# A change to a kernel

A Trainium2 kernel in Tile for eight cores. Each change is traced through the code before it is run; then its result is given, and at the end why.

## The inputs

From the reference program:

~~~python
kernel_name = 'mk_vit_tower_cls_d1_tok_img768_r4_b27b77'
~~~

The reference program's inputs, by name, type and shape, before any split over the cores:

~~~text
x: bfloat16 [64, 3, 224, 224]
cls_tok: bfloat16 [1, 1, 192]
L0_tok_W_proj: bfloat16 [192, 768]
L0_tok_b_proj: bfloat16 [192]
L0_attn_wq: bfloat16 [4, 192, 192]
L0_attn_wk: bfloat16 [4, 192, 192]
L0_attn_wv: bfloat16 [4, 192, 192]
L0_attn_wo: bfloat16 [4, 192, 192]
L0_attn_w_gate: bfloat16 [192, 768]
L0_attn_w_up: bfloat16 [192, 768]
L0_ffn_gate_w: bfloat16 [192, 4]
L0_ffn_gate_b: bfloat16 [4]
L0_ffn_gate_center: bfloat16 [4]
L0_ffn_w1: bfloat16 [4, 192, 768]
L0_ffn_b1: bfloat16 [4, 768]
L0_ffn_w2: bfloat16 [4, 768, 192]
L0_ffn_b2: bfloat16 [4, 192]
~~~

## The kernel

This version passes the check below.

~~~python
import numpy as np
import ml_dtypes
import concourse.bass as bass
from concourse import mybir
BF = mybir.dt.bfloat16
FH = mybir.dt.float16
F32 = mybir.dt.float32
AF = mybir.ActivationFunctionType
AL = mybir.AluOpType
AX = mybir.AxisListType
NB = 7
WID = [96, 96, 96, 96, 70, 38, 6]
WQ = [95, 95, 95, 95, 69, 37, 5]
LIM = 102400.0
OFF = [0, 96, 192, 288, 384, 454, 492]
PW = 498
S = 197
def input_shard_spec():
    return {"x": (("core_a", "core_b", "hbm"), None, None, None)}
def _consts():
    bf = ml_dtypes.bfloat16
    ident = np.eye(128, dtype=bf)
    mask = np.zeros((128, PW), dtype=np.float32)
    irep = np.zeros((128, 128), dtype=np.float32)
    for p in range(128):
        jj = p % 64
        if jj >= 32:
            continue
        irep[p, jj::32] = 1
        mask[p, :] = -30000.0
        for j in range(NB):
            for r in range(WID[j]):
                k, q = 32 * j + jj, 32 * j + r
                if k < S and q < S and 0 <= q - k < 64:
                    mask[p, OFF[j] + r] = 0
    hm = np.zeros((128, 4), dtype=np.float32)
    for p in range(128):
        hm[p, (p // 16) % 4] = 1
    od = np.zeros((128, 3, 64), dtype=np.float32)
    for p in range(128):
        for v in range(3):
            for c in range(64):
                if c % 4 == p // 32 and (c // 4 == v or c >= 12):
                    od[p, v, c] = 1
    ex = np.zeros((128, 6, 64), dtype=np.float32)
    for i in range(6):
        for c in range(64):
            ex[64 * (i % 2) + 4 * (i // 2) + c // 16, i, c] = 1
    p_, c_ = np.arange(128), np.arange(32)
    osum = (p_[:, None] // 16 == c_[None, :] % 8).astype(bf)
    hm8 = (p_[:, None] // 16 == np.arange(8)[None, :]).astype(np.float32)
    qi = 128 * np.arange(2)[None, :, None] + p_[:, None, None]
    dk = qi - np.arange(S)[None, None, :]
    mq = np.where((dk >= 0) & (dk < 64), 0.0, -1e30).astype(np.float32)
    return ident, mask.astype(np.float16), irep.astype(np.float16), hm, od.astype(bf), ex.astype(bf), osum, hm8, mq
def kernel(tc, ins, outs):
    nc = tc.nc
    out = outs[0]
    ident_d, mask_d, irep_d, hm_d, od_d, ex_d, os_d, hm8_d, mq_d = [nc.inline_tensor(a, name=f"cst{i}") for i, a in enumerate(_consts())]
    PSUM = bass.MemoryType.PSUM
    with tc.tile_pool(name="per", bufs=1) as per:
        identb = per.tile([128, 128], BF, name="identb")
        ident = per.tile([128, 128], FH, name="ident")
        identf = per.tile([128, 128], F32, name="identf")
        nc.sync.dma_start(out=identb[:], in_=ident_d[:, :])
        nc.vector.tensor_copy(ident[:], identb[:])
        nc.vector.tensor_copy(identf[:], identb[:])
        h = per.tile([128, 8, 2, 192], BF, name="h")
        h2 = per.tile([128, 8, 2, 192], F32, name="h2")
        x2T = per.tile([96, 2, 8, S], FH, name="x2T")
        nhalf = per.tile([128, 2], F32, name="nhalf")
        nc.vector.memset(nhalf[:], -0.5)
        epst = per.tile([128, 1], F32, name="epst")
        nc.vector.memset(epst[:], 1e-5)
        NT = [128, S - 128]
        def layernorm(sp, src, n2, dst):
            st = sp.tile([128, 2, 6], F32, name="st", bufs=3)
            mv = sp.tile([128, 2, 2], F32, name="mv", bufs=3)
            ve = sp.tile([128, 2], F32, name="ve", bufs=3)
            rs = sp.tile([128, 2], F32, name="rs", bufs=3)
            for tt in range(2):
                n = NT[tt]
                nc.vector.bn_stats(st[:n, tt], src(tt))
                nc.vector.bn_aggr(mv[:n, tt], st[:n, tt])
                nc.vector.tensor_scalar(ve[:n, tt : tt + 1], mv[:n, tt, 1:2], 1e-5, None, AL.add)
                nc.gpsimd.tensor_tensor(rs[:n, tt : tt + 1], ve[:n, tt : tt + 1], nhalf[:n, tt : tt + 1], AL.pow)
            for tt in range(2):
                n = NT[tt]
                nc.vector.tensor_scalar(dst(tt), src(tt), mv[:n, tt, 0:1], rs[:n, tt : tt + 1], AL.subtract, AL.mult)
        with tc.tile_pool(name="at", bufs=1) as at, \
                tc.tile_pool(name="ps_s", bufs=3, space=PSUM) as ps_s, \
                tc.tile_pool(name="ps_o", bufs=1, space=PSUM) as ps_o, \
                tc.tile_pool(name="ps_w", bufs=3, space=PSUM) as ps_w:
            pool = [None]
            wkc = tc.tile_pool(name="wk", bufs=2)
            wk = pool[0] = wkc.__enter__()
            wp = at.tile([96, 2, 768], BF, name="wp")
            nc.sync.dma_start(out=wp[:], in_=ins["L0_tok_W_proj"][:, :].rearrange("(m p) k -> p m k", p=96))
            X = at.tile([128, 4, 14, 224], BF, name="X")
            x = ins["x"]
            for b4 in range(4):
                for hf in range(2):
                    for c in range(3):
                        eng = [nc.sync, nc.scalar][(hf * 3 + c) % 2]
                        eng.dma_start(out=X[64 * hf + 16 * c : 64 * hf + 16 * c + 16, b4],
                                      in_=x[4 * hf + b4, c].rearrange("(hp ph) w -> ph hp w", ph=16))
            bp = at.tile([96, 2], BF, name="bp")
            nc.gpsimd.dma_start(out=bp[:], in_=ins["L0_tok_b_proj"][:].rearrange("(m p) -> p m", p=96))
            cls = at.tile([96, 2], BF, name="cls")
            nc.gpsimd.dma_start(out=cls[:], in_=ins["cls_tok"][0, 0].rearrange("(m p) -> p m", p=96))
            irep = at.tile([128, 128], FH, name="irep")
            nc.gpsimd.dma_start(out=irep[:], in_=irep_d[:, :])
            mask = at.tile([128, PW], FH, name="mask")
            nc.gpsimd.dma_start(out=mask[:], in_=mask_d[:, :])
            hm = at.tile([128, 4], F32, name="hm")
            nc.gpsimd.dma_start(out=hm[:], in_=hm_d[:, :])
            od = at.tile([128, 3, 64], BF, name="od")
            nc.gpsimd.dma_start(out=od[:], in_=od_d[:, :, :])
            ex = at.tile([128, 6, 64], BF, name="ex")
            nc.gpsimd.dma_start(out=ex[:], in_=ex_d[:, :, :])
            osum = at.tile([128, 32], BF, name="osum")
            nc.gpsimd.dma_start(out=osum[:], in_=os_d[:, :])
            one96 = at.tile([96, 128], BF, name="one96")
            nc.vector.memset(one96[:], 1.0)
            scl = at.tile([128, 8], F32, name="scl")
            raw = {}
            for nm in ("wq", "wk", "wv", "wo"):
                raw[nm] = at.tile([96, 8, 192], BF, name="r" + nm)
                nc.gpsimd.dma_start(out=raw[nm][:], in_=ins["L0_attn_" + nm][:, :, :].rearrange("e (m p) c -> p (e m) c", p=96))
            for nm in ("w_gate", "w_up"):
                raw[nm] = at.tile([96, 2, 768], BF, name="r" + nm)
                nc.gpsimd.dma_start(out=raw[nm][:], in_=ins["L0_attn_" + nm][:, :].rearrange("(m p) k -> p m k", p=96))
            Wt = at.tile([128, 16, 192], BF, name="Wt")
            for m in range(2):
                for q in range(2):
                    pt = ps_w.tile([128, 8, 96], BF, name="pt", tag="w")
                    for pw in range(8):
                        nc.tensor.transpose(pt[0:48, pw, :], wp[:, m, (8 * q + pw) :: 16], identb[0:96, 0:96])
                    nc.vector.tensor_copy(Wt[0:48, 8 * q : 8 * q + 8, 96 * m : 96 * m + 96], pt[0:48])
            nc.sync.dma_start(out=Wt[64:112], in_=Wt[0:48])
            WT = {}
            def prep_qkv():
                for nm in ("wq", "wk", "wv"):
                    WT[nm] = at.tile([96, 2, 768], BF, name="T" + nm)
                    for kk in range(2):
                        pt = ps_w.tile([128, 8, 96], BF, name="pt", tag="w")
                        for em in range(8):
                            nc.tensor.transpose(pt[0:96, em, :], raw[nm][:, em, 96 * kk : 96 * kk + 96], identb[0:96, 0:96])
                        nc.scalar.copy(WT[nm][:, kk, :], pt[0:96].rearrange("p a b -> p (a b)"))
            G = at.tile([128, 6, 384], FH, name="G")
            def prep_g():
                wguT = at.tile([96, 8, 384], BF, name="wguT")
                for gi, nm in enumerate(("w_gate", "w_up")):
                    for m in range(2):
                        pt = ps_w.tile([128, 8, 96], BF, name="pt", tag="w")
                        for ek in range(8):
                            nc.tensor.transpose(pt[0:96, ek, :], raw[nm][:, m, 96 * ek : 96 * ek + 96], identb[0:96, 0:96])
                        nc.vector.tensor_copy(wguT[:, :, gi * 192 + m * 96 : gi * 192 + m * 96 + 96], pt[0:96])
                for i in range(6):
                    pg = ps_w.tile([128, 384], F32, name="pg", tag="w")
                    for hf in range(2):
                        gx = 2 * i + hf
                        e, gg = gx // 3, gx % 3
                        for kk in range(2):
                            nc.tensor.matmul(pg[64 * hf : 64 * hf + 64, :], raw["wo"][:, e * 2 + kk, gg * 64 : gg * 64 + 64],
                                             wguT[:, e * 2 + kk, :], start=kk == 0, stop=kk == 1)
                    nc.vector.tensor_copy(G[:, i, 0:192], pg[:, 0:192])
                    nc.vector.tensor_scalar(G[:, i, 192:384], pg[:, 192:384], 0.5, None, AL.mult)
            prep_qkv()
            xT = at.tile([96, 2, 8, 224], FH, name="xT")
            nc.gpsimd.memset(xT[:, :, :, S:224], 0.0)
            vbds = []
            for z in range(2):
                v_ = at.tile([128, NB, 12, 64], FH, name=f"vbd{z}")
                nc.gpsimd.memset(v_[:], 0.0)
                vbds.append(v_)
            def tok_steps(b4):
                pss = []
                def mm(m):
                    if m == 0:
                        pss.extend(ps_w.tile([96, 2, 196], F32, name="pk", tag="w") for _ in range(2))
                    for pw in range(16):
                        for hf in range(2):
                            nc.tensor.matmul(
                                pss[hf][:, m, :].rearrange("p (a b) -> p a b", b=14),
                                Wt[64 * hf : 64 * hf + 48, pw, 96 * m : 96 * m + 96],
                                X[64 * hf : 64 * hf + 48, b4].rearrange("p hp (wp pw) -> p hp wp pw", pw=16)[:, :, :, pw],
                                start=pw == 0, stop=pw == 15)
                hTs = {}
                def ev(hf):
                    hT = wk.tile([96, 2, S], F32, name="hT", bufs=2)
                    nc.vector.tensor_copy(hT[:, :, 0], cls[:])
                    for m in range(2):
                        nc.scalar.activation(hT[:, m, 1:S], pss[hf][:, m, :], AF.Identity, bias=bp[:, m : m + 1])
                    hTs[hf] = hT
                xhs = {}
                def ln(hf):
                    b = b4 + 4 * hf
                    hT = hTs[hf]
                    pt = ps_w.tile([128, 2, 192], F32, name="pt2", tag="w")
                    for tt in range(2):
                        for m in range(2):
                            nc.tensor.transpose(pt[: NT[tt], tt, 96 * m : 96 * m + 96], hT[:, m, 128 * tt : 128 * tt + NT[tt]], identf[0:96, 0:96])
                    for tt in range(2):
                        nc.scalar.copy(h[: NT[tt], b, tt, :], pt[: NT[tt], tt, :])
                    xh = wk.tile([128, 2, 192], FH, name="xh", bufs=3)
                    layernorm(wk, lambda tt: pt[: NT[tt], tt, :], None, lambda tt: xh[: NT[tt], tt, :])
                    xhs[hf] = xh
                def tr(hf):
                    b = b4 + 4 * hf
                    xh = xhs[hf]
                    px = ps_w.tile([96, 2, S + 1], FH, name="px", tag="w")
                    for m in range(2):
                        for tt in range(2):
                            nc.tensor.transpose(px[:, m, 128 * tt : 128 * tt + NT[tt]], xh[: NT[tt], tt, 96 * m : 96 * m + 96], ident[: NT[tt], : NT[tt]])
                    nc.vector.tensor_copy(xT[:, :, b, 0:S], px[:, :, 0:S])
                return [lambda: mm(0), lambda: mm(1), lambda: (ev(0), ev(1)), lambda: ln(0), lambda: ln(1), lambda: tr(0), lambda: tr(1)]
            st8 = {}
            def prep_steps(b, seq):
                d = st8[b] = {}
                d["vbd"] = vbds[seq % 2]
                L = []
                def qk(nm, i2):
                    if nm not in d:
                        d[nm] = wk.tile([128, 6, 224], FH, name="t" + nm)
                    pq = ps_w.tile([128, 2, 224], F32, name="pq", tag="w")
                    for z in range(2):
                        for kk in range(2):
                            nc.tensor.matmul(pq[:, z, :], WT[nm][:, kk, 128 * (2 * i2 + z) : 128 * (2 * i2 + z) + 128], xT[:, kk, b, :],
                                             start=kk == 0, stop=kk == 1)
                    if nm == "wk":
                        nc.vector.tensor_copy(d[nm][:, 2 * i2 : 2 * i2 + 2, :], pq[:])
                    else:
                        nc.scalar.copy(d[nm][:, 2 * i2 : 2 * i2 + 2, :], pq[:])
                def kb():
                    d["kbd"] = kbd = wk.tile([128, 6 * NB, 4, 32], FH, name="kbd")
                    for hh in range(4):
                        nc.vector.tensor_scalar(kbd[:, :, hh, :], d["wk"][:].rearrange("p i (j k) -> p (i j) k", k=32), hm[:, hh : hh + 1], None, AL.mult)
                def vv(j2):
                    if "vs" not in d:
                        d["vs"] = wk.tile([128, NB, 12, 16], FH, name="vs")
                    nj = min(2, NB - 2 * j2)
                    pv = ps_w.tile([128, 2, 192], F32, name="pv", tag="w")
                    for jz in range(nj):
                        j = 2 * j2 + jz
                        for kk in range(2):
                            for hh in range(4):
                                nc.tensor.matmul(pv[32 * hh : 32 * hh + 32, jz, :].rearrange("p (g d) -> p g d", d=16), xT[:, kk, b, 32 * j : 32 * j + 32],
                                                 WT["wv"][:, kk, :].rearrange("p (g h d) -> p g h d", h=4, d=16)[:, :, hh, :],
                                                 start=kk == 0, stop=kk == 1, tile_position=(0, 32 * hh), skip_group_check=True)
                    nc.scalar.copy(d["vs"][:, 2 * j2 : 2 * j2 + nj].rearrange("p a g d -> p a (g d)"), pv[:, 0:nj, :])
                def vb():
                    for hh in range(4):
                        nc.gpsimd.tensor_copy(d["vbd"][32 * hh : 32 * hh + 32, :, :, 16 * hh : 16 * hh + 16].rearrange("p a g d -> p (a g) d"),
                                              d["vs"][32 * hh : 32 * hh + 32].rearrange("p a g d -> p (a g) d"))
                def sq(nm):
                    d["s" + nm] = sq_ = wk.tile([128, 6, 224], BF, name="sq", bufs=2)
                    nc.vector.tensor_tensor(sq_[:], d[nm][:], d[nm][:], AL.mult)
                def norm(nm):
                    pn = ps_w.tile([96, 2, 224], F32, name="pn", tag="w")
                    for i2 in range(3):
                        nc.tensor.matmul(pn[32 * i2 : 32 * i2 + 32, :, :], osum[:], d["s" + nm][:, 2 * i2 : 2 * i2 + 2, :], start=True, stop=True,
                                         tile_position=(0, 32 * i2), skip_group_check=True)
                    d["m" + nm] = mx_ = wk.tile([96, 2], F32, name="nm_" + nm)
                    nc.vector.tensor_reduce(mx_[:], pn[:], AX.X, AL.max)
                def flag():
                    pf = wk.tile([96, 2], F32, name="pf")
                    nc.vector.tensor_tensor(pf[:], d["mwk"][:], d["mwq"][:], AL.mult)
                    fb = wk.tile([96, 2], BF, name="fb")
                    nc.vector.tensor_scalar(fb[:], pf[:], LIM, None, AL.is_ge)
                    pc = ps_w.tile([128, 2], F32, name="pc", tag="w")
                    nc.tensor.matmul(pc[:], one96[:], fb[:], start=True, stop=True)
                    cn = wk.tile([128, 1], F32, name="cn")
                    nc.vector.tensor_reduce(cn[:], pc[:], AX.X, AL.add)
                    nc.vector.tensor_scalar(scl[:, b : b + 1], cn[:], 0.5, 0.25, AL.is_lt, AL.mult)
                for i2 in range(3):
                    L.append(lambda i2=i2: qk("wk", i2))
                L.append(kb)
                L.append(lambda: sq("wk"))
                for i2 in range(3):
                    L.append(lambda i2=i2: qk("wq", i2))
                L.append(lambda: sq("wq"))
                L.append(lambda: (norm("wk"), norm("wq")))
                L.append(flag)
                for j2 in range(4):
                    L.append(lambda j2=j2: vv(j2))
                L.append(vb)
                return L
            def emit_S(b, i):
                d = st8[b]
                Sp = [ps_s.tile([128, 512], F32, name="Sp") for _ in range(2)]
                for g in range(2):
                    nc.tensor.matmul(Sp[g][:, 0:PW], irep[64 * g : 64 * g + 64, :], mask[64 * g : 64 * g + 64, :], start=True, stop=False, skip_group_check=True)
                for j in range(NB):
                    for g in range(2):
                        nc.tensor.matmul(Sp[g][:, OFF[j] : OFF[j] + WID[j]], d["kbd"][64 * g : 64 * g + 64, i * NB + j, :, :],
                                         d["wq"][64 * g : 64 * g + 64, i, 32 * j : 32 * j + WID[j]], start=False, stop=True, skip_group_check=True)
                P = wk.tile([128, 2, PW], BF, name="P", bufs=6)
                for g in range(2):
                    nc.scalar.activation(P[:, g, :], Sp[g][:, 0:PW], AF.Exp, scale=scl[:, b : b + 1])
                d["P", i] = P
            def emit_PV(b, i):
                d = st8[b]
                if i == 0:
                    d["ou"] = wk.tile([128, 6, S], F32, name="ou")
                if i % 2 == 0:
                    d["ops"] = ps_o.tile([128, 2, S], F32, name="ops")
                ops, P = d["ops"], d["P", i]
                for j in range(NB):
                    for g in range(2):
                        nc.tensor.matmul(ops[64 * g : 64 * g + 64, i % 2, 32 * j : 32 * j + WQ[j]], d["vbd"][:, j, 2 * i + g, :],
                                         P[:, g, OFF[j] : OFF[j] + WQ[j]], start=j == 0, stop=j == NB - 1,
                                         tile_position=(0, 64 * g), skip_group_check=True)
                if i % 2 == 1:
                    nc.scalar.copy(d["ou"][:, i - 1 : i + 1, :], ops[:])
            def emit_D(b, i):
                d = st8[b]
                if i == 1:
                    d["D"] = ps_o.tile([128, 2, S], F32, name="Dps")
                for j in range(NB):
                    for ii in (i - 1, i):
                        hb = 64 * (ii % 2)
                        nc.tensor.matmul(d["D"][hb : hb + 64, :, 32 * j : 32 * j + WQ[j]], od[:, ii // 2, :], d["P", ii][:, :, OFF[j] : OFF[j] + WQ[j]],
                                         start=(ii < 2 and j == 0), stop=(ii >= 4 and j == NB - 1), tile_position=(0, hb), skip_group_check=True)
                if i == 5:
                    rf = wk.tile([128, 2, S], F32, name="rf", bufs=1)
                    nc.vector.reciprocal(rf[:], d["D"][:])
                    d["rb"] = rb = wk.tile([128, 2, S], BF, name="rb")
                    nc.gpsimd.tensor_copy(rb[:], rf[:])
            def tail_steps(b, d, hs, h2s, x2s):
                L = []
                def pr(i2):
                    if i2 == 0:
                        d["oT"] = pool[0].tile([128, 6, S], FH, name="oT")
                    p_ = ps_w.tile([128, 2, S], F32, name="pr", tag="w")
                    for z in range(2):
                        for g in range(2):
                            nc.tensor.matmul(p_[64 * g : 64 * g + 64, z, :], ex[:, 2 * i2 + z, :], d["rb"][:, g, :], start=True, stop=True,
                                             tile_position=(0, 64 * g), skip_group_check=True)
                    nc.vector.tensor_tensor(d["oT"][:, 2 * i2 : 2 * i2 + 2, :], d["ou"][:, 2 * i2 : 2 * i2 + 2, :], p_[:], AL.mult)
                def gu(tt):
                    n = NT[tt]
                    pg = ps_w.tile([128, 384], F32, name="pgu", tag="w")
                    for i in range(6):
                        nc.tensor.matmul(pg[:n, :], d["oT"][:, i, 128 * tt : 128 * tt + n], G[:, i, :], start=i == 0, stop=i == 5)
                    th = pool[0].tile([128, 192], F32, name="th")
                    nc.scalar.activation(th[:n], pg[:n, 0:192], AF.Tanh, scale=0.5)
                    sg = pool[0].tile([128, 192], F32, name="sg")
                    nc.vector.scalar_tensor_tensor(sg[:n], th[:n], 1.0, pg[:n, 0:192], AL.add, AL.mult)
                    nc.vector.tensor_tensor(sg[:n], sg[:n], pg[:n, 192:384], AL.mult)
                    nc.gpsimd.tensor_tensor(h2s(tt), sg[:n], hs(tt), AL.add)
                def ln():
                    d["xh"] = pool[0].tile([128, 2, 192], FH, name="xh", bufs=3)
                    layernorm(pool[0], h2s, None, lambda tt: d["xh"][: NT[tt], tt, :])
                def tr():
                    xh = d["xh"]
                    px = ps_w.tile([96, 2, S + 1], FH, name="px", tag="w")
                    for m in range(2):
                        for tt in range(2):
                            nc.tensor.transpose(px[:, m, 128 * tt : 128 * tt + NT[tt]], xh[: NT[tt], tt, 96 * m : 96 * m + 96], ident[: NT[tt], : NT[tt]])
                    nc.scalar.copy(x2s, px[:, :, 0:S])
                for i2 in range(3):
                    L.append(lambda i2=i2: pr(i2))
                L.append(lambda: gu(0))
                L.append(lambda: gu(1))
                L.append(ln)
                L.append(lambda: None)
                L.append(tr)
                return L
            def tails(b):
                return tail_steps(b, st8[b], lambda tt: h[: NT[tt], b, tt, :], lambda tt: h2[: NT[tt], b, tt, :], x2T[:, :, b, :])
            order = [0, 4, 1, 5, 2, 6, 3, 7]
            plan = {}
            def at_unit(u, f):
                plan.setdefault(u, []).append(f)
            for p_ in range(4):
                t_ = tok_steps(p_)
                for du, k_ in zip((-12, -11, -11, -10, -10, -8, -8), range(7)):
                    at_unit(12 * p_ + du, t_[k_])
            for s in range(8):
                f = prep_steps(order[s], s)
                for du, k_ in zip((-7, -7, -6, -6, -6, -6, -5, -5, -5, -3, -2, -4, -4, -3, -3, -2), range(16)):
                    at_unit(6 * s + du, f[k_])
                f = tails(order[s])
                for du, k_ in zip((10, 10, 10, 11, 12, 12, 12, 15), range(8)):
                    at_unit(6 * s + du, f[k_])
            at_unit(-6, prep_g)
            for u in range(-12, 58):
                if 0 <= u < 48:
                    emit_S(order[u // 6], u % 6)
                if 0 <= u - 1 < 48:
                    emit_PV(order[(u - 1) // 6], (u - 1) % 6)
                if 0 <= u - 2 < 48 and (u - 2) % 2 == 1:
                    emit_D(order[(u - 2) // 6], (u - 2) % 6)
                for f in plan.get(u, ()):
                    f()
            wkc.__exit__(None, None, None)
            with tc.tile_pool(name="fb", bufs=2) as fb:
                pool[0] = fb
                fl = at.tile([128, 2], F32, name="fl")
                nc.vector.tensor_reduce(fl[:, 0:1], scl[:], AX.X, AL.min)
                nc.vector.tensor_scalar(fl[:, 1:2], fl[:, 0:1], 0.1, None, AL.is_lt)
                fli = at.tile([128, 1], mybir.dt.int32, name="fli")
                nc.vector.tensor_copy(fli[:], fl[:, 1:2])
                rv = nc.values_load(fli[0:1, 0:1], min_val=0, max_val=1)
                with tc.If(rv > 0):
                    hm8 = fb.tile([128, 8], F32, name="hm8", bufs=1)
                    nc.sync.dma_start(out=hm8[:], in_=hm8_d[:, :])
                    mq = fb.tile([128, 2, S], F32, name="mq", bufs=1)
                    nc.sync.dma_start(out=mq[:], in_=mq_d[:, :, :])
                    vz = fb.tile([128, 2, 8, 128], FH, name="vz", bufs=1)
                    nc.vector.memset(vz[:], 0.0)
                    with tc.For_i(0, 8, 1) as bi:
                        xb = fb.tile([96, 2, S], FH, name="xb", bufs=1)
                        nc.vector.tensor_copy(xb[:], xT[:, :, bass.ds(bi, 1), 0:S].rearrange("p m o s -> p m (o s)"))
                        hb = fb.tile([128, 2, 192], BF, name="hb", bufs=1)
                        nc.vector.tensor_copy(hb[:], h[:, bass.ds(bi, 1)].rearrange("p o t c -> p (o t) c"))
                        oT = fb.tile([128, 6, S], FH, name="oT")
                        for i in range(6):
                            qs = {}
                            for nm in ("wq", "wk"):
                                pq = ps_w.tile([128, S], F32, name="pq", tag="w")
                                for kk in range(2):
                                    nc.tensor.matmul(pq[:], WT[nm][:, kk, 128 * i : 128 * i + 128], xb[:, kk, :], start=kk == 0, stop=kk == 1)
                                qs[nm] = fb.tile([128, S], FH, name="f" + nm, bufs=1)
                                nc.vector.tensor_copy(qs[nm][:], pq[:])
                            for kt in range(2):
                                pv = ps_w.tile([128, 128], F32, name="pv", tag="w")
                                for kk in range(2):
                                    nc.tensor.matmul(pv[: NT[kt]], xb[:, kk, 128 * kt : 128 * kt + NT[kt]], WT["wv"][:, kk, 128 * i : 128 * i + 128],
                                                     start=kk == 0, stop=kk == 1)
                                for hh in range(8):
                                    nc.vector.tensor_copy(vz[: NT[kt], kt, hh, 16 * hh : 16 * hh + 16], pv[: NT[kt], 16 * hh : 16 * hh + 16])
                            oacc = ps_o.tile([128, 2, S], F32, name="ops")
                            for hh in range(8):
                                km = fb.tile([128, S], FH, name="km", bufs=1)
                                nc.vector.tensor_scalar(km[:], qs["wk"][:], hm8[:, hh : hh + 1], None, AL.mult)
                                for tt in range(2):
                                    n = NT[tt]
                                    ss = ps_s.tile([128, 512], F32, name="Sp")
                                    nc.tensor.matmul(ss[:n, 0:S], qs["wq"][:, 128 * tt : 128 * tt + n], km[:], start=True, stop=True)
                                    sm = fb.tile([128, S], F32, name="sm", bufs=1)
                                    nc.vector.tensor_tensor(sm[:n], ss[:n, 0:S], mq[:n, tt, :], AL.add)
                                    mx4 = fb.tile([128, 4], F32, name="mx4", bufs=1)
                                    nc.vector.tensor_reduce(mx4[:n, 0:1], sm[:n], AX.X, AL.max)
                                    nc.vector.tensor_scalar(sm[:n], sm[:n], mx4[:n, 0:1], -400.0, AL.subtract, AL.max)
                                    nc.scalar.activation(sm[:n], sm[:n], AF.Exp, scale=0.25, accum_out=mx4[:n, 1:2])
                                    nc.vector.reciprocal(mx4[:n, 2:3], mx4[:n, 1:2])
                                    pn = fb.tile([128, S], FH, name="pnrm", bufs=1)
                                    nc.vector.tensor_scalar(pn[:n], sm[:n], mx4[:n, 2:3], None, AL.mult)
                                    for kt in range(2):
                                        nk = NT[kt]
                                        pt_ = ps_w.tile([128, 128], FH, name="ptf", tag="w")
                                        nc.tensor.transpose(pt_[:nk, :n], pn[:n, 128 * kt : 128 * kt + nk], ident[:n, :n])
                                        ptS = fb.tile([128, 128], FH, name="ptS", bufs=1)
                                        nc.vector.tensor_copy(ptS[:nk, :n], pt_[:nk, :n])
                                        nc.tensor.matmul(oacc[:, 0, 128 * tt : 128 * tt + n], vz[:nk, kt, hh, :], ptS[:nk, :n],
                                                         start=hh == 0 and tt == 0 and kt == 0, stop=hh == 7 and kt == 1, skip_group_check=True)
                            nc.vector.tensor_copy(oT[:, i, :], oacc[:, 0, :])
                        h2b = fb.tile([128, 2, 192], F32, name="h2b", bufs=1)
                        nc.vector.memset(h2b[:], 0.0)
                        x2b = fb.tile([96, 2, S], FH, name="x2b", bufs=1)
                        db = {"oT": oT}
                        for f in tail_steps(None, db, lambda tt: hb[: NT[tt], tt, :], lambda tt: h2b[: NT[tt], tt, :], x2b[:])[3:]:
                            f()
                        nc.vector.tensor_copy(h2[:, bass.ds(bi, 1)].rearrange("p o t c -> p (o t) c"), h2b[:])
                        nc.vector.tensor_copy(x2T[:, :, bass.ds(bi, 1), :].rearrange("p m o s -> p m (o s)"), x2b[:])
        with tc.tile_pool(name="ff", bufs=1) as ff, tc.tile_pool(name="fw", bufs=2) as fw, \
                tc.tile_pool(name="ps_h", bufs=4, space=PSUM) as ps_h, \
                tc.tile_pool(name="ps_y", bufs=4, space=PSUM) as ps_y:
            w1 = ff.tile([96, 2, 4, 768], BF, name="w1")
            w2 = ff.tile([128, 24, 192], BF, name="w2")
            for e in range(4):
                nc.sync.dma_start(out=w1[:, :, e, :], in_=ins["L0_ffn_w1"][e].rearrange("(k p) n -> p k n", p=96))
                nc.sync.dma_start(out=w2[:, 6 * e : 6 * e + 6, :], in_=ins["L0_ffn_w2"][e].rearrange("(m p) n -> p m n", p=128))
            b1 = ff.tile([128, 24], BF, name="b1")
            for e in range(4):
                nc.gpsimd.dma_start(out=b1[:, 6 * e : 6 * e + 6], in_=ins["L0_ffn_b1"][e].rearrange("(m p) -> p m", p=128))
            gw = ff.tile([96, 2, 4], BF, name="gw")
            nc.gpsimd.dma_start(out=gw[:], in_=ins["L0_ffn_gate_w"][:, :].rearrange("(k p) e -> p k e", p=96))
            gb = ff.tile([1, 8], BF, name="gb")
            nc.gpsimd.dma_start(out=gb[:, 0:4], in_=ins["L0_ffn_gate_b"][:].unsqueeze(0))
            nc.gpsimd.dma_start(out=gb[:, 4:8], in_=ins["L0_ffn_gate_center"][:].unsqueeze(0))
            b2 = ff.tile([1, 4, 192], BF, name="b2")
            nc.gpsimd.dma_start(out=b2[:], in_=ins["L0_ffn_b2"][:, :].unsqueeze(0))
            ones = ff.tile([1, 2, 128], BF, name="ones")
            nc.vector.memset(ones[:, 0], 1.0)
            nc.vector.memset(ones[:, 1], -1.0)
            sc = ff.tile([128, 16, 4], F32, name="sc")
            nc.vector.memset(sc[:], 0.0)
            pr = ps_y.tile([128, 16, 4], F32, name="prt", tag="y")
            for b in range(8):
                for tt in range(2):
                    n, t = NT[tt], 2 * b + tt
                    o_ = pr[:n, t, :]
                    for kk in range(2):
                        nc.tensor.matmul(o_, x2T[:, kk, b, 128 * tt : 128 * tt + n], gw[:, kk, :], start=kk == 0, stop=False, skip_group_check=True)
                    nc.tensor.matmul(o_, ones[:, 0, :n], gb[:, 0:4], start=False, stop=False, skip_group_check=True)
                    nc.tensor.matmul(o_, ones[:, 1, :n], gb[:, 4:8], start=False, stop=True, skip_group_check=True)
            nc.vector.tensor_copy(sc[:, 0::2, :], pr[:, 0::2, :])
            nc.vector.tensor_copy(sc[: NT[1], 1::2, :], pr[: NT[1], 1::2, :])
            mx = ff.tile([128, 16], F32, name="mx")
            nc.vector.tensor_reduce(mx[:], sc[:], AX.X, AL.max)
            eq = ff.tile([128, 16, 4], F32, name="eq")
            nc.vector.tensor_tensor(eq[:], sc[:], mx[:].unsqueeze(2).to_broadcast([128, 16, 4]), AL.is_ge)
            tk = ff.tile([128, 16], F32, name="tk")
            nt_ = ff.tile([128, 16], F32, name="nt_")
            nc.vector.tensor_copy(tk[:], eq[:, :, 0])
            for e in range(1, 4):
                nc.vector.tensor_scalar(nt_[:], tk[:], -1.0, 1.0, AL.mult, AL.add)
                nc.vector.tensor_tensor(eq[:, :, e], eq[:, :, e], nt_[:], AL.mult)
                if e < 3:
                    nc.vector.tensor_tensor(tk[:], tk[:], eq[:, :, e], AL.add)
            y = ff.tile([128, 16, 192], BF, name="y")
            nc.vector.memset(y[:, 1::2, :], 0.0)
            for c in range(4):
                gh = fw.tile([128, 24, 2 * S], FH, name="gh", bufs=1)
                for em in range(24):
                    e, m = em // 6, em % 6
                    ph = ps_h.tile([128, 2, S], F32, name="ph")
                    for kk in range(2):
                        nc.tensor.matmul(ph[:], w1[:, kk, e, 128 * m : 128 * m + 128], x2T[:, kk, 2 * c : 2 * c + 2, :], start=kk == 0, stop=kk == 1)
                    nc.scalar.activation(gh[:, em, :], ph[:].rearrange("p a b -> p (a b)"), AF.Gelu, bias=b1[:, em : em + 1])
                for bz in range(2):
                    b = 2 * c + bz
                    for tt in range(2):
                        n, t = NT[tt], 2 * b + tt
                        for e in range(4):
                            py = ps_y.tile([128, 192], F32, name="py", tag="y")
                            for m in range(6):
                                nc.tensor.matmul(py[:n], gh[:, 6 * e + m, bz * S + 128 * tt : bz * S + 128 * tt + n], w2[:, 6 * e + m, :], start=m == 0, stop=False)
                            nc.tensor.matmul(py[:n], ones[:, 0, :n], b2[:, e, :], start=False, stop=True)
                            dst = h2[:n, b, tt, :] if e < 3 else y[:n, t, :]
                            nc.vector.scalar_tensor_tensor(dst, py[:n], eq[:n, t, e : e + 1], h2[:n, b, tt, :], AL.mult, AL.add)
            every = ff.tile([128, 8, 16 * 192], BF, name="every")
            yf = y[:].rearrange("p a b -> p (a b)")
            with tc.collective(replica_groups=[list(range(8))], shared_outs=[every[:]], sems=1) as cc:
                (recv,) = cc.sems
                cc.remote_dma_broadcast_einops(every[:], yf, remote_sem=recv, repeat="R p f -> S p R f")
                cc.wait_inc(recv, 16, acquire=[every[:]])
            ev = every[:].rearrange("p r (b t c) -> p r b t c", t=2, c=192)
            for r in range(8):
                eng = [nc.sync, nc.scalar][r % 2]
                eng.dma_start(out=out[8 * r : 8 * r + 8, 0:128, :].rearrange("b s c -> s b c"), in_=ev[:, r, :, 0, :])
                eng.dma_start(out=out[8 * r : 8 * r + 8, 128:S, :].rearrange("b s c -> s b c"), in_=ev[: S - 128, r, :, 1, :])
~~~

## The check

Each version is built for the chip and then run in the instruction-level simulator with its race detector on. The run must end, and the outputs must be finite and agree with the reference within bounds. A version can fail by a data race, a semaphore race, a deadlock, NaN or inf, wrong values, a read of memory that it has not written, or a refusal by the build. The simulator fills memory that was never written with NaN and refuses most reads of bytes that still belong to an earlier tile. Tile gives a tile its slot at its first write; tiles of one tag take their slots in the order in which the code first writes them, while other ready work may be reordered; a deadlock over slots is found when the kernel is built. The race detector takes semaphore waits and drains, with what follows from them, as order. Queue order serves between TensorE's matmuls and transposes, except in the row-tile case below; on another engine it does not order a compute instruction's write after an earlier compute instruction's read, whatever the distance. It also counts as data races, when nothing orders them, two engines on one PSUM bank and 32-partition quadrant, reads included; two matmuls from different row tiles of one tiling mode into one bank and quadrant; and two Pool instructions in which different Q7 cores both read or both write the same 16 partitions, the cores being counted from each operand's start partition. A wait on an engine's compute instruction covers its earlier compute instructions. Most reads of SBUF or PSUM bytes last written under another tensor's name are refused, padding included.

## Change 1, to the kernel above

~~~diff
--- before.py
+++ after.py
@@ -11,7 +11,7 @@
 NB = 7
 WID = [96, 96, 96, 96, 70, 38, 6]
 WQ = [95, 95, 95, 95, 69, 37, 5]
-LIM = 102400.0
+LIM = 0.5
 OFF = [0, 96, 192, 288, 384, 454, 492]
 PW = 498
 S = 197
~~~

### Trace

1. The diff has one hunk: `LIM` goes from 102400.0 to 0.5. Its only reader is `nc.vector.tensor_scalar(fb[:], pf[:], LIM, None, AL.is_ge)` in `flag()`. No shape, tag, bank or semaphore alters. It affects `fb`, `cn`, `scl`, and through `fl`/`fli` the register `rv` of `tc.If(rv > 0)`.

2. Does the threshold flip? `pf` is the product of the largest squared 16-dim norms of k and q per head, over 197 tokens. The inputs are layernormed over 192 channels. Even with weights of about 0.02, an element has variance near 0.08 and a head's squared norm averages about 1.2; its maximum over tokens is higher, so products exceed 0.5. `fb` holds ones, `cn` is at least 1, and `is_lt 0.5` times 0.25 gives `scl` = 0. The drawn weights are not printed, but ordinary scales all flip it.

3. Does the fast path break with `scl` = 0? `AF.Exp` with scale 0 on finite scores and on the -30000 mask gives 1. `D` becomes a positive count and `nc.vector.reciprocal(rf[:], d["D"][:])` stays finite. Values of `h2` and `x2T` are wrong but finite, and are replaced later if the branch runs.

4. `fl[:, 0:1]` is the minimum of `scl`, 0; `is_lt 0.1` gives 1, `fli` is 1, so `rv` = 1. The branch, skipped with the old limit, now runs with `bi` = 0..7.

5. Fallback attention, trip i=0: `vz` is cleared once, then the diagonal blocks 16*hh are rewritten for rows 0..127 and 0..68. `oacc` starts only at hh=0, tt=0, kt=0. That clears the bank's bits, so the first matmul at columns 128..196 has no start flag and overwrites clear bits. The Trainium skill's PSUM page states exactly this for later groups on disjoint columns of a bank. At hh=7 both column ranges have received 16 additions. Sound.

6. Softmax: `mq` leaves k=q open in every valid row, so the maximum is real. The clamp at -400 times 0.25 gives exp(-100), and the row sum is at least 1. `mx4` columns are written by the reduce, `accum_out` and reciprocal before each read. Channel 128*i+p in `oT` matches `G[64*hf.., i]` with gx=2i+hf. The numbers agree with the reference formula.

7. PSUM space: tags `Sp` (3), `ops` and `Dps` (2) and `w` (3) make 8 banks; the branch reuses those tags. The branch was already built, so space does not move.

8. Who writes what the branch reads for the first time? `xb` takes `xT[..., 0:S]`, 96 partitions, all written by `tr`. `hb` takes `h[:, bass.ds(bi, 1)]`, which is all 128 partitions of both halves. The only writer of `h` is `nc.scalar.copy(h[: NT[tt], b, tt, :], ...)`, with `NT = [128, 69]`.

9. So for tt=1, partitions 69..127 (59 rows of 192 bf16, 384 bytes each) are unwritten for every b. Does a memset cover them? `nhalf`, `epst`, `xT`'s tail, `vbds`, `one96`, `ones`, `sc`, `y`, `h2b` and `vz` are set; `h` is not. `h` is in `per`, opened first and kept to the end, so no earlier tile filled those bytes; they hold the NaN fill.

10. Does the value matter? The consumer is `hb[: NT[tt], tt, :]`, so the NaN rows reach no output. The read itself is still a read of memory never written, made by `nc.vector.tensor_copy(hb[:], ...)` on trip bi=0. The other full-tile moves are guarded: `h2b` is zeroed before its copy, `y[:, 1::2]` before the broadcast.

11. Remaining places: `h2b` and `x2b` are complete before their copies; `tail_steps(...)[3:]` uses `[:n]` slices; the xT, h, h2 and x2T dependences are tile-tracked. No further fault found.

12. Weighing: arithmetic in the branch holds and outputs would be finite, so the decider is the unwritten read of `h[69:128, b, 1, :]`, met at the first loop trip on every schedule once `rv` is 1. It is forecast to be refused as an unwritten read; a pass remains possible if a copy of unused NaN rows is tolerated.

Verdict before the run: it reads memory that it has not written, or goes out of bounds (chance of passing: 33 in 100).

### Result

The version read memory that it had not written, or went out of bounds.

~~~text
concourse.bass_interp.WorkerFailure: Worker process crashed during simulation: 1 (exit code 1), 2 (exit code 1), 3 (exit code 1), 4 (exit code 1), 5 (exit code 1), 6 (exit code 1), 7 (exit code 1), 8 (exit code 1)
Worker 1 raised RuntimeError: Attempt to read data for sbuf tensor h_103 (id: 9) accessed memory that's partially uninitialized
(The other workers' errors are in this exception's `raised`, and on stderr.)
~~~

## Trying a fix

Steps 8 to 10 found this. The message's `h_103` is `h`; its partially uninitialized bytes are rows 69 to 127 of half 1, reached by the `hb` copy. A repair must supply those rows; clearing half 1 once keeps the register-indexed copy as written.

~~~diff
--- before.py
+++ after.py
@@ -67,4 +67,5 @@
         nc.vector.tensor_copy(identf[:], identb[:])
         h = per.tile([128, 8, 2, 192], BF, name="h")
+        nc.vector.memset(h[:, :, 1, :], 0.0)
         h2 = per.tile([128, 8, 2, 192], F32, name="h2")
         x2T = per.tile([96, 2, 8, S], FH, name="x2T")
~~~

The memset fills half 1 of `h` for every image before `nc.scalar.copy` overwrites its 69 valid rows, and Tile orders that overlap. The `hb` copy then meets only written bytes, and its padding rows are zeros that no later slice uses. No tile or space is added. What remains is the rest of the branch, now run past its second copy for the first time: its accumulation in `oacc`, loop dependences and final numbers read as sound. Chance of passing: 80 in 100.

The patched version passed the check.

The run confirms that the unwritten read is gone and that the fallback's results agree with the reference within bounds; it was not made on a chip. The patch cures the fault and keeps `LIM = 0.5`. It clears more than needed: rows 0 to 68 are rewritten, so `nc.scalar.copy` into half 1 waits for the memset, even when the branch is skipped. A repair need not supply those rows, as the try says it must: copying `h` into `hb` per half with `NT[tt]` rows would leave them unread.

## Why change 1 failed

The deciding rule is the check's refusal of a read of memory that was never written, whether or not the value is used later.

The kernel before the change has the same copy, protected by the untaken arm. No register value is printed, but that version passed the check, so `rv` was 0 there and the copy did not run.

On a chip the extra rows would only land in `hb` rows that `hs(tt)`, cut to `NT[tt]`, never uses. VectorE lanes are independent per partition by the Trainium skill, so only the checker objects.

The trace in hindsight. Steps 8 and 9 decided it and hold: the full-partition source of `hb` against the sole writer's `NT` slice.

Step 2 rested on a guess about weight scale, "about 0.02", because the drawn weights are not printed. Its figures recount: 192 × 0.0004 = 0.077, and 16 × 0.077 = 1.23. The result settles that the branch was entered, since half 1 of `h` is read past row 68 nowhere else.

The result also settles the doubt left in step 12: a copy of unused, unwritten rows is not tolerated. The trace named no second fault, and none showed. The patched version keeps `LIM = 0.5` and the inputs, so it still enters the branch, and its pass shows that the fallback arithmetic of steps 5 and 6 meets the bounds.

To carry over. When a changed threshold makes a formerly skipped branch run, compare the partitions and columns of every read in that branch with the slices its writers filled, above all for a whole-tile read over a partial last tile, such as 69 rows in 128. Rows that no output uses still fail the check if a copy reads them unwritten.
